# A change to a kernel

A Trainium2 kernel in raw Bass. Each change is traced through the code before it is run; then its result is given, and at the end why.

## The inputs

From the reference program:

~~~python
kernel_name = 'mk_conv_seq_d4_conv_nhwc768_r4_56dfe1'
~~~

The reference program's inputs, by name, type and shape:

~~~text
x: float32 [8, 16, 16, 192]
L0_conv_n1_w: float32 [192]
L0_conv_n1_b: float32 [192]
L0_conv_qkv_w: float32 [192, 576]
L0_conv_qkv_b: float32 [576]
L0_conv_proj_w: float32 [192, 192]
L0_conv_proj_b: float32 [192]
L0_conv_rel_pos_h: float32 [27, 16]
L0_conv_rel_pos_w: float32 [27, 16]
L0_conv_n2_w: float32 [192]
L0_conv_n2_b: float32 [192]
L0_conv_lin1_w: float32 [192, 768]
L0_conv_lin1_b: float32 [768]
L0_conv_lin2_w: float32 [768, 192]
L0_conv_lin2_b: float32 [192]
L1_conv_ln1_g: float32 [192]
L1_conv_ln1_b: float32 [192]
L1_conv_qkv_w: float32 [192, 576]
L1_conv_qkv_b: float32 [576]
L1_conv_proj_w: float32 [192, 192]
L1_conv_proj_b: float32 [192]
L1_conv_rel_pos_h: float32 [27, 16]
L1_conv_rel_pos_w: float32 [27, 16]
L1_conv_ln2_g: float32 [192]
L1_conv_ln2_b: float32 [192]
L1_conv_mlp_w1: float32 [192, 768]
L1_conv_mlp_b1: float32 [768]
L1_conv_mlp_w2: float32 [768, 192]
L1_conv_mlp_b2: float32 [192]
L2_conv_w1r: float32 [8, 24, 24]
L2_conv_w1i: float32 [8, 24, 24]
L2_conv_b1r: float32 [8, 24]
L2_conv_b1i: float32 [8, 24]
L2_conv_w2r: float32 [8, 24, 24]
L2_conv_w2i: float32 [8, 24, 24]
L2_conv_b2r: float32 [8, 24]
L2_conv_b2i: float32 [8, 24]
L3_conv_w1: float32 [2, 8, 24, 24]
L3_conv_b1: float32 [2, 8, 24]
L3_conv_w2: float32 [2, 8, 24, 24]
L3_conv_b2: float32 [2, 8, 24]
~~~

## The kernel

This version passes the check below. Parts that the changes do not touch are left out, as marked.

~~~python
import concourse.bass as bass
from concourse import mybir
from contextlib import ExitStack
F32 = mybir.dt.float32
F32R = mybir.dt.float32r
ALU = mybir.AluOpType
ACT = mybir.ActivationFunctionType
AX = mybir.AxisListType
B, HH, WW, C = 8, 16, 16, 192
PAIRS = B // 2
JOBS = 2 * PAIRS
WS = 14
NH, HD = 12, 16
HALF = WS // 2 * WS
WIN = WS * WS
TOK = 2 * HH * WW
CUT = TOK - 2 * WIN
CUT0 = 2 * WIN
PADS = WIN + 2
KEYS = TOK + PADS
CK = (CUT + PADS) // 3
G = 2
HG = NH // G
TILES = TOK // 128
RT = 2 * WS - 1
RK = WS * HG
MLP = 4 * C
MC = MLP // 128
QSCALE = HD ** -0.5
EPS = [1e-5, 1e-6]
BIG = -1.0e30
BIAS = 64
CLASS, NEG = 120, 126
UNITS = 9
HEADS = 4 * UNITS
EARLY = 12
LAST = UNITS - 1
FREQ = HH * (WW // 2 + 1)
FC = FREQ // 2
LAMBDA = 0.01
FWD = [1.0 / 16, 1.0]
INV = [1.0 / 16, 1.0 / 256]
def layer(n):
    return n // PAIRS
def pair(n):
    return n % PAIRS
def window(u):
    return u % 3
def slot(n, u):
    return (UNITS * n + u) % 4
def head(i):
    return 4 * (i // 12) + i % 4
def first_of_layer(n):
    return n % PAIRS == 0
def front_uses(n):
    pads = [["p0"], ["p1"]] if first_of_layer(n) else [[], []]
    uses = ["x0", "x1", "q0", "k0", "h0", "w0", "H0", "W0", *pads[0], "q1", "k1", *pads[1]]
    uses += ["h1", "w1", "H1", "W1", "v0", "v1", "v2"]
    return uses + ["t3"] if first_of_layer(n) else uses
FRONT = [(n, use) for n in range(JOBS) for use in front_uses(n)]
PROJ_BANK = (0, 1, 4, 2)
UP_BANK = (4, 3)
DOWN_BANK = (2, 3, 2, 4)
BIAS_ORDER = ("h a w", "w h a")
def front_bank(n, use):
    return 6 + FRONT.index((n, use)) % 2
def pieces(x, y, order="a h w"):
    sizes = dict(zip("ahw", (2, HH, WW)))
    a = y.rearrange(f"p ({order}) -> p a h w", **sizes)
    return [
        (x[:, 0:CUT0].rearrange("p (a h w) -> p a h w", a=2, h=WS), a[:, :, 0:WS, 0:WS]),
        (x[:, CUT0:CUT0 + 56].rearrange("p (a h w) -> p a h w", a=2, h=WS), a[:, :, 0:WS, WS:WW]),
        (x[:, CUT0 + 56:TOK].rearrange("p (a h w) -> p a h w", a=2, h=2), a[:, :, WS:HH, :]),
    ]
def build(nc, d):
    with ExitStack() as ctx:
        x_all = ctx.enter_context(nc.sbuf_tensor("x_all", [128, PAIRS, TILES, C], F32))
        bank = [ctx.enter_context(nc.psum_tensor(f"bank{i}", [128, 512], F32)) for i in range(8)]
        program(nc, d, x_all, bank, fourier_consts(nc, ctx))
def fourier_consts(nc, ctx):
    def sb(name, shape):
        return ctx.enter_context(nc.sbuf_tensor(name, shape, F32))
    fwd = sb("fwd", [128, 2, 2, FC])
    inv = sb("inv", [FC, 2, 2, 128])
    w1 = [sb(f"w1_{l}", [128, 4, 128]) for l in range(2)]
    w2 = [sb(f"w2_{l}", [128, 4, 96]) for l in range(2)]
    b1 = [sb(f"b1_{l}", [128, 4]) for l in range(2)]
    return fwd, inv, w1, w2, b1, ctx.enter_context(nc.semaphore("f_consts"))
def program(nc, d, x_all, bank, consts):
    with ExitStack() as ctx:
        def sb(name, shape, dtype=F32):
            return ctx.enter_context(nc.sbuf_tensor(name, shape, dtype))
        def sem(name):
            return ctx.enter_context(nc.semaphore(name))
# ... lines 95 to 117 left out
        PT = sb("PT", [128, 8, 2 * WIN])
# ... lines 119 to 130 left out
        with ExitStack() as first:
            q_aug = first.enter_context(nc.sbuf_tensor("q_aug", [128, NH, TOK], F32R))
            k_aug = first.enter_context(nc.sbuf_tensor("k_aug", [128, NH, KEYS], F32R))
        fold = [sb(f"fold{k}", [128, 2, 2, 4, 64]) for k in range(3)]
        y_out = sb("y_out", [128, TILES, C])
# ... lines 136 to 145 left out
        S = {k: sem(k) for k in names}
        PER = dict(stats1=1, stats2=1, aggr1=1, aggr2=1, veps1=1, veps2=1, rstd1=1, rstd2=1, xn1=1, xn2=1, xT_mm=2,
# ... lines 148 to 154 left out
        ld_static = sem("ld_static")
        ld_back = [sem(f"ld_back{l}") for l in range(2)]
        preset = sem("preset")
        static = sem("static")
        f_preset = sem("f_preset")
        sums = sem("sums")
        folded = sem("folded")
        stored = sem("stored")
        cls_done = sem("cls_done")
        cls_in = sem("cls_in")
        q_in = [sem(f"q_in{g}") for g in range(G)]
        k_in = [sem(f"k_in{g}") for g in range(G)]
        p_in = [sem(f"p_in{g}") for g in range(G)]
        neg_in = [sem(f"neg_in{k}") for k in range(4)]
        block = ctx.enter_context(nc.Block())
        PRESETS = 9
        F_PRESETS = 4 + 3
        Q_DMA, K_DMA, P_DMA = 16 * 8, 16 * 4, 16 * 4
        LD_FRONT, LD_BACK, LD_STATIC = 16 * 4, 16 * 7, 16 * 3
        def need(eng, name, n, k):
            if n >= 0:
                eng.wait_ge(S[name], n * PER[name] + k)
        def neg_count(n, u):
            U = UNITS * n + u
            return 16 * sum(1 if window(k % UNITS) == 2 else 2 for k in range(U % 4, U + 1, 4))
        def columns(u):
            return (CUT0, CUT) if window(u) == 2 else (WIN * window(u), WIN)
        def x(n):
            return x_all[:, pair(n), :, :]
        @block.sync
        def _(sp):
            def load(dst, src, done):
                sp.dma_start(dst, src).then_inc(done, 16)
            def load_x(p):
                load(x_all[:, p, :, :], d["x"][2 * p:2 * p + 2].rearrange("a h w c -> (a h w) c")
                     .rearrange("(t p) c -> p t c", p=128), ld_x[p])
            def load_front(l):
                load(affine[l][:, :, :], d["affine"][l], ld_front[l])
                load(w_qkv[l][0:96, :, :], d["qkv_w"][l].rearrange("(g p) n -> p g n", g=G), ld_front[l])
                load(w_qkv[l][96:97, 0, :], d["qkv_b"][l].rearrange("(a n) -> a n", a=1), ld_front[l])
                load(w_rel[l][:, :], d["rel"][l], ld_front[l])
            def load_back(l):
                load(w_proj[l][0:96, :, :], d["proj_w"][l].rearrange("(g p) n -> p g n", g=G), ld_back[l])
                load(w_proj[l][96:97, 0, :], d["proj_b"][l].rearrange("(a n) -> a n", a=1), ld_back[l])
                load(b_down[l][:, :], d["down_b"][l].rearrange("(a n) -> a n", a=1).broadcast_to([128, C]), ld_back[l])
                load(b_up[l][:, :], d["up_b"][l], ld_back[l])
                load(w_up[l][:, :, :], d["up_w"][l].rearrange("(g p) n -> p g n", g=G), ld_back[l])
                load(w_down[l][:, 0:3, :], d["down_w"][l].rearrange("(g p) n -> p g n", g=MC)[:, 0:3, :], ld_back[l])
                load(w_down[l][:, 3:6, :], d["down_w"][l].rearrange("(g p) n -> p g n", g=MC)[:, 3:6, :], ld_back[l])
            def send_keys(n, g):
                need(sp, "st_mm", n - 1, 4 * (6 if g == 0 else UNITS))
                need(sp, "k_lo", n, g + 1)
                for z in range(2):
                    for r in (z, z + 2):
                        load(k_aug[r:BIAS:4, HG * g:HG * g + HG, 0:TOK].bitcast(F32), st_k[:, g, z, :].bitcast(F32), k_in[g])
            def send_pads(n, g):
                if first_of_layer(n):
                    sp.wait_ge(S["p_lo"], 2 * layer(n) + g + 1)
                    for z in range(2):
                        for r in (z, z + 2):
                            load(k_aug[r:BIAS:4, HG * g:HG * g + HG, TOK:KEYS].bitcast(F32),
                                 st_p[:, g, z, :].bitcast(F32), p_in[g])
            def send_queries(n, g):
                need(sp, "st_mm", n - 1, 4 * (6 if g == 0 else UNITS))
                need(sp, "q_lo", n, g + 1)
                for z in range(2):
                    for r in (2 * z, 2 * z + 1):
                        load(q_aug[r:BIAS:4, HG * g:HG * g + HG, :].bitcast(F32), st_q[:, g, z, :].bitcast(F32), q_in[g])
            def send_bias(n, g, a):
                need(sp, "st_mm", n - 1, 4 * (6 if g == 0 else UNITS))
                need(sp, "r_lo", n, 2 * g + a + 1)
                for z in range(2):
                    load(q_aug[BIAS + 2 * a + z:CLASS:4, HG * g:HG * g + HG, :].bitcast(F32), st_r[:, g, a, z, :].bitcast(F32), q_in[g])
            load_x(0)
            load(ident[:, :], d["ident"], ld_static)
            load(cls[:, :], d["q_class"], ld_static)
            load(k_static[64:128, :], d["k_static"], ld_static)
            load_front(0)
            load_x(1)
            load_back(0)
            for p in (2, 3):
                load_x(p)
            sp.wait_ge(cls_done, 1)
            load(q_aug[CLASS:CLASS + 6, :, :].bitcast(F32), cls_r[:, :].bitcast(F32).unsqueeze(1).to_broadcast([6, NH, TOK]), cls_in)
            def send(n):
                for g in range(G):
                    send_queries(n, g)
                    send_keys(n, g)
                    send_bias(n, g, 0)
                    send_bias(n, g, 1)
                    send_pads(n, g)
            send(0)
            for n in range(JOBS):
                if n + 1 < JOBS:
                    send(n + 1)
                if n == 0:
                    load_front(1)
                if n == 1:
                    load_back(1)
                if n == 2:
                    load(fwd[:, :, :, :], d["fwd"], f_consts)
                    load(inv[:, :, :, :], d["inv"], f_consts)
                    for l in range(2):
                        load(w1[l][:, :, :], d["fw1"][l], f_consts)
                        load(w2[l][:, :, :], d["fw2"][l], f_consts)
                        load(b1[l][:, :], d["fb1"][l], f_consts)
            for i in range(PAIRS):
                sp.wait_ge(S["unfolded"], 2 * i + 2)
                load(d["out"][2 * i:2 * i + 2].rearrange("a h w c -> (a h w) c").rearrange("(t p) c -> p t c", p=128),
                     y_out[:, :, :], stored)
            sp.wait_ge(stored, 16 * PAIRS)
        @block.tensor
        def _(pe):
            t_ = nc.tensor
            pe.wait_ge(preset, PRESETS)
            pe.wait_ge(ld_static, LD_STATIC)
            def front_free(n, use):
# ... lines 272 to 280 left out
                elif kind == "p":
                    pe.wait_ge(S["p_lo"], 2 * layer(m) + j + 1)
                elif kind in "hw":
                    need(pe, "rt_copy", m, 2 * j + "hw".index(kind) + 1)
# ... lines 285 to 288 left out
                else:
                    pe.wait_ge(S["t_copy"], layer(m) + 1)
            def transpose_x(n):
                need(pe, "xn1", n, 1)
                for g in range(G):
                    front_free(n, f"x{g}")
                    b = bank[front_bank(n, f"x{g}")]
                    for t in range(TILES):
                        last = t_.transpose(b[0:96, 128 * t:128 * t + 128], xn[:, 0, t, 96 * g:96 * g + 96], ident[:, :])
                    last.then_inc(S["xT_mm"], 1)
# ... lines 299 to 311 left out
            def queries_in(n, g, first, count):
                project(n, f"q{g}", 0, 0, first, count, TOK // 2, "q_mm")
            def keys_in(n, g, first, count):
                project(n, f"k{g}", 0, C, first, count, TOK // 2, "k_mm")
            def pads_in(n, g):
                project(n, f"p{g}", TOK, C, 0, 2, PADS, "p_mm")
            def bias(n, g, a, lo, hi):
                l = layer(n)
                use = f"{'hw'[a]}{g}"
                if lo == 0:
                    front_free(n, use)
                    need(pe, "q_nat", n, g + 1)
                b = bank[front_bank(n, use)]
                for k in range(lo, hi):
                    at = a * RT * HG + (WS - 1 - k % WS) * HG
                    last = t_.matmul(b[32 * (k % 4):32 * (k % 4) + 32, RK * (k // 4):RK * (k // 4) + RK],
                                     q_nat[:, g, 32 * k:32 * k + 32] if a == 0 else q_nat[:, g, k:TOK:WW], w_rel[l][:, at:at + RK], start=True, stop=True)
                if hi == HH:
                    last.then_inc(S["r_tok"], 1)
            def transpose_bias(n, g, a):
                use = f"{'HW'[a]}{g}"
                front_free(n, use)
                need(pe, "rt_copy", n, 2 * g + a + 1)
                b = bank[front_bank(n, use)]
                for k in range(4):
                    last = t_.transpose(b[0:RK, 128 * k:128 * k + 128], rt[:, a, RK * k:RK * k + RK], ident[:, :])
                last.then_inc(S["r_mm"], 1)
            def value_tile(n, use, k, t):
                l = layer(n)
                c0, rows = (HALF * t, HALF) if t < 4 else (CUT0 + CK * (t - 4), CK)
                for g in range(G):
                    ins = t_.matmul(bank[front_bank(n, use)][0:rows, C * k:C * k + C], xT[0:97 - g, g, c0:c0 + rows],
                                    w_qkv[l][0:97 - g, g, 2 * C:3 * C], start=(g == 0), stop=(g == 1))
                return ins
            def values_in(n, j):
                front_free(n, f"v{j}")
                for k in range(2):
                    last = value_tile(n, f"v{j}", k, 2 * j + k)
                last.then_inc(S["v_mm"], 1)
            def pad_values_in(n):
                front_free(n, "t3")
                value_tile(n, "t3", 0, 6).then_inc(S["t_mm"], 1)
            def scores(n, i):
                u, h = i // 4, head(i)
                g = h // HG
                if i in (0, 14):
                    pe.wait_ge(k_in[g], K_DMA * (n + 1))
                    pe.wait_ge(q_in[g], Q_DMA * (n + 1))
                    pe.wait_ge(p_in[g], P_DMA * (layer(n) + 1))
                if n == 0 and i == 0:
                    pe.wait_ge(static, 2)
                    pe.wait_ge(cls_in, 16)
                if i >= 2:
                    need(pe, "max", n, i - 1)
                else:
                    need(pe, "max", n - 1, HEADS - 1 + i)
                    need(pe, "x1", n - 1, 4)
                b = bank[i % 2]
                c, m = columns(u)
                if window(u) == 2:
                    last = t_.matmul(b[0:CUT, 0:CUT + PADS], q_aug[0:NEG, h, c:c + m], k_aug[0:NEG, h, c:KEYS],
                                     start=True, stop=True)
                else:
                    for r in range(2):
                        last = t_.matmul(b[0:HALF, WIN * r:WIN * r + WIN], q_aug[0:NEG, h, c + HALF * r:c + HALF * r + HALF],
                                         k_aug[0:NEG, h, c:c + WIN], start=True, stop=True)
# ... lines 378 to 406 left out
            def values(n, u, k):
                c, m = columns(u)
                rows, count, t0 = (CK, 3, 4) if window(u) == 2 else (HALF, 2, 2 * window(u))
                if k == 0:
                    need(pe, "exp", n, 4 * u + 4)
                    if u == 0:
                        need(pe, "v_copy", n, 3)
                        pe.wait_ge(S["t_copy"], layer(n) + 1)
                        need(pe, "out", n - 1, 4)
                    if u >= 1:
# ... lines 417 to 425 left out
            def transpose_o(n, hg):
                need(pe, "o_copy", n, 3 * hg + 3)
                if hg >= 1:
                    need(pe, "o_tok", n, hg)
                else:
                    need(pe, "o_tok", n - 1, 3)
                need(pe, "negT", n, min(3 * hg + 7, UNITS))
                for t in range(TILES):
                    last = t_.transpose(bank[5][:, 128 * t:128 * t + 128], o_nat[:, hg % 2, 128 * t:128 * t + 128], ident[:, :])
                last.then_inc(S["ot_mm"], 1)
            def transpose_out(n):
                need(pe, "o_tok", n, 3)
                need(pe, "exp", n, HEADS)
                for g in range(G):
                    for t in range(TILES):
                        last = t_.transpose(bank[2 + g][0:96, 128 * t:128 * t + 128], o_tok[:, t, 96 * g:96 * g + 96], ident[:, :])
                    last.then_inc(S["oT_mm"], 1)
            def project_out(n, t):
                l = layer(n)
                if t == 0:
                    need(pe, "oT_dve", n, 1)
                    need(pe, "oT_act", n, 1)
                    need(pe, "max", n, HEADS)
                    pe.wait_ge(ld_back[l], LD_BACK)
                for g in range(G):
                    last = t_.matmul(bank[PROJ_BANK[t]][:, 0:C], yT[0:97 - g, g, 128 * t:128 * t + 128],
                                     w_proj[l][0:97 - g, g, :], start=(g == 0), stop=(g == 1))
                last.then_inc(S["proj"], 1)
            def transpose_y(n):
                need(pe, "xn2", n, 1)
                for g in range(G):
                    for t in range(TILES):
                        last = t_.transpose(bank[2 + g][0:96, 128 * t:128 * t + 128], xn[:, 1, t, 96 * g:96 * g + 96], ident[:, :])
                    last.then_inc(S["x2_mm"], 1)
# ... lines 460 to 470 left out
            def down(n, t, f):
                l = layer(n)
                if t == 0 and f == 0:
                    need(pe, "gelu", n, MC)
                if t == 2 and f == 0:
                    need(pe, "out", n, 1)
                ins = t_.matmul(bank[DOWN_BANK[t]][:, 0:C], hidden[:, f, 128 * t:128 * t + 128],
                                w_down[l][:, f, :], start=(f == 0), stop=(f == MC - 1))
                if f == MC - 1:
                    ins.then_inc(S["down"], 1)
            def early_scores(n, i):
                scores(n, i)
                if i % 4 == 0 and i:
                    transpose_max(n, i // 4 - 1)
            transpose_x(0)
            pe.wait_ge(ld_front[0], LD_FRONT)
            queries_in(0, 0, 0, 4)
            keys_in(0, 0, 0, 4)
            for a in range(2):
                bias(0, 0, a, 0, HH)
            for a in range(2):
                transpose_bias(0, 0, a)
            pads_in(0, 0)
            queries_in(0, 1, 0, 4)
            keys_in(0, 1, 0, 4)
            pads_in(0, 1)
            for a in range(2):
                bias(0, 1, a, 0, HH)
            for i in range(EARLY):
# ... lines 500 to 510 left out
            for n in range(JOBS):
                more = n + 1 < JOBS
                for u in range(UNITS):
                    for e in range(4):
# ... lines 515 to 524 left out
                        if more:
                            if (u, e) == (0, 0):
                                transpose_x(n + 1)
                                pe.wait_ge(ld_front[layer(n + 1)], LD_FRONT)
                            if u in (1, 2) and e in (0, 3):
                                queries_in(n + 1, 0, 2 * (u - 1) + e // 3, 1)
                            if u in (3, 4) and e in (0, 3):
                                keys_in(n + 1, 0, 2 * (u - 3) + e // 3, 1)
                            if u in (5, 6) and e in (0, 3):
                                bias(n + 1, 0, u - 5, 8 * (e // 3), 8 * (e // 3) + 8)
                            if u == 7 and e in (0, 3):
                                transpose_bias(n + 1, 0, e // 3)
                            if (u, e) == (8, 0) and first_of_layer(n + 1):
                                pads_in(n + 1, 0)
                            if u == 8 and e in (0, 3):
                                queries_in(n + 1, 1, e // 3, 1)
                if more:
                    queries_in(n + 1, 1, 2, 2)
                for k in range(3):
# ... lines 544 to 619 left out
        def _(pool):
# ... lines 621 to 628 left out
            def rsqrt(n, k):
                need(pool, f"veps{k}", n, 1)
                need(pool, f"xn{k}", n - 1, 1)
                g_.tensor_tensor(rstd[:, k - 1, :], veps[:, k - 1, :], half_pow[:, :], ALU.pow).then_inc(S[f"rstd{k}"], 1)
            def sum_q(n, g):
                need(pool, "q_lo", n, g + 1)
                need(pool, "r_mm", n - 1, 2 * g + 2)
                hi, lo = (st_q[:, g, z, :].bitcast(F32) for z in range(2))
                for (a, y), (b, _) in zip(pieces(hi, q_nat[:, g, :], "h a w"), pieces(lo, q_nat[:, g, :], "h a w")):
                    last = g_.tensor_tensor(y, a, b, ALU.add)
                last.then_inc(S["q_nat"], 1)
            def add_down_bias(n):
                need(pool, "xn2", n, 1)
                pool.wait_ge(ld_back[layer(n)], LD_BACK)
                g_.tensor_tensor(x(n), x(n), b_down[layer(n)][:, :].unsqueeze(1).to_broadcast([128, TILES, C]), ALU.add)\
                    .then_inc(S["x1b"], 1)
            def normalise(n):
                need(pool, "rstd1", n, 1)
                need(pool, "xT_mm", n - 1, 2)
                for t in range(TILES):
                    last = g_.tensor_scalar(xn[:, 0, t, :], x(n)[:, t, :], moments[:, 0, t, 0:1], rstd[:, 0, t:t + 1],
                                            ALU.subtract, ALU.mult)
                last.then_inc(S["xn1"], 1)
# ... lines 652 to 661 left out
                    last.then_inc(folded, 1)
            def unfold_output(i):
                need(pool, "fold", 2 * i + 1, 2)
                if i:
                    pool.wait_ge(stored, 16 * i)
                for c, op in enumerate((ALU.add, ALU.subtract)):
                    for a in range(2):
                        last = g_.tensor_tensor(y_out[:, 2 * a + c, :].rearrange("p (g e) -> p g e", g=4),
                                                channels(fold[2], 0, a), channels(fold[2], 1, a), op)
                    last.then_inc(S["unfolded"], 1)
            rsqrt(0, 1)
            sum_q(0, 0)
            sum_q(0, 1)
            rsqrt(1, 1)
            normalise(1)
            for n in range(JOBS):
                if n + 1 < JOBS:
                    sum_q(n + 1, 0)
                    sum_q(n + 1, 1)
                else:
                    need(pool, "st_mm", n, HEADS)
                    need(pool, "out", PAIRS, 4)
                    fold_input(0)
                rsqrt(n, 2)
# ... lines 686 to 696 left out
        def _(dve):
# ... lines 698 to 702 left out
            def moments_of(n, k):
                for t in range(TILES):
                    last = v.bn_aggr(moments[:, k - 1, t, :], stats[:, k - 1, t, :])
                last.then_inc(S[f"aggr{k}"], 1)
                need(dve, f"aggr{k}", n, 1)
                need(dve, f"rstd{k}", n - 1, 1)
                v.tensor_scalar(veps[:, k - 1, :], moments[:, k - 1, :, 1], EPS[layer(n)], None, ALU.add)\
                    .then_inc(S[f"veps{k}"], 1)
            def norm_stats(n):
                if n < PAIRS:
                    dve.wait_ge(ld_x[n], 16)
                else:
                    need(dve, "out", n - PAIRS, 4)
                for t in range(TILES):
                    last = v.bn_stats(stats[:, 0, t, :], x(n)[:, t, :])
                last.then_inc(S["stats1"], 1)
                need(dve, "stats1", n, 1)
                need(dve, "xn1", n - 1, 1)
                moments_of(n, 1)
            def add_projection(n):
                for step in range(TILES + 1):
                    if step < TILES:
                        add_proj(n, step)
                    if step >= 1:
                        need(dve, "x1", n, step)
                        last = v.bn_stats(stats[:, 1, step - 1, :], x(n)[:, step - 1, :])
                last.then_inc(S["stats2"], 1)
                need(dve, "stats2", n, 1)
                moments_of(n, 2)
            def normalise(n, k):
                need(dve, f"rstd{k}", n, 1)
                need(dve, ["xT_mm", "x2_mm"][k - 1], n - 1, 2)
                for t in range(TILES):
                    last = v.tensor_scalar(xn[:, k - 1, t, :], x(n)[:, t, :], moments[:, k - 1, t, 0:1],
                                           rstd[:, k - 1, t:t + 1], ALU.subtract, ALU.mult)
                last.then_inc(S[f"xn{k}"], 1)
            def place_x(n):
                l = layer(n)
                need(dve, "xT_mm", n, 1)
                need(dve, "v_mm", n - 1, 3)
                dve.wait_ge(ld_front[l], LD_FRONT)
                for dst, src in pieces(xT[0:96, 0, 0:TOK], bank[front_bank(n, "x0")][0:96, :]):
                    last = v.tensor_scalar(dst, src, affine[l][:, 0, 0:1], affine[l][:, 1, 0:1], ALU.mult, ALU.add)
                last.then_inc(S["xT_dve"], 1)
            def q_low(n, g):
                need(dve, "q_hi", n, g + 1)
                v.tensor_tensor(st_q[:, g, 1, :], bank[front_bank(n, f"q{g}")][0:96, :], st_q[:, g, 0, :].bitcast(F32),
                                ALU.subtract).then_inc(S["q_lo"], 1)
            def k_low(n, g):
                need(dve, "k_hi", n, g + 1)
                v.scalar_tensor_tensor(out=st_k[:, g, 1, :], in0=bank[front_bank(n, f"k{g}")][0:96, :], scalar=QSCALE,
                                       in1=st_k[:, g, 0, :].bitcast(F32), op0=ALU.mult, op1=ALU.subtract)\
                    .then_inc(S["k_lo"], 1)
            def p_low(n, g):
                dve.wait_ge(S["p_hi"], 2 * layer(n) + g + 1)
                v.scalar_tensor_tensor(out=st_p[:, g, 1, :], in0=bank[front_bank(n, f"p{g}")][0:96, 0:PADS], scalar=QSCALE,
                                       in1=st_p[:, g, 0, :].bitcast(F32), op0=ALU.mult, op1=ALU.subtract)\
                    .then_inc(S["p_lo"], 1)
            def r_low(n, g, a):
                need(dve, "r_hi", n, 2 * g + a + 1)
                src = bank[front_bank(n, f"{'HW'[a]}{g}")][0:RK, :]
                for (lo, s), (hi, _) in zip(pieces(st_r[:, g, a, 1, :], src, BIAS_ORDER[a]),
                                            pieces(st_r[:, g, a, 0, :].bitcast(F32), src, BIAS_ORDER[a])):
                    last = v.tensor_tensor(lo, s, hi, ALU.subtract)
                last.then_inc(S["r_lo"], 1)
# ... lines 768 to 779 left out
            def copy_max(n, u):
                need(dve, "nt_mm", n, u + 1)
                if u >= 4:
                    dve.wait_ge(neg_in[slot(n, u)], neg_count(n, u - 4))
                elif n >= 1:
                    dve.wait_ge(neg_in[slot(n, u)], neg_count(n - 1, u + UNITS - 4))
                rows, m = (4, CUT) if window(u) == 2 else (8, HALF)
                v.tensor_copy(negT[0:rows, slot(n, u), 0:m], bank[5][0:rows, 0:m]).then_inc(S["negT"], 1)
            def divide(n, hg):
                need(dve, "ot_mm", n, hg + 1)
                if hg == 0:
                    need(dve, "oT_mm", n - 1, 2)
                o = bank[5][:, :].rearrange("p (t e m) -> p t e m", t=TILES, e=4)
                v.reciprocal(inv_sum[:, hg % 2, :, :], o[:, :, :, HD]).then_inc(S["inv_sum"], 1)
                need(dve, "inv_sum", n, hg + 1)
                v.tensor_tensor(o_tok[:, :, 64 * hg:64 * hg + 64].rearrange("p t (e c) -> p t e c", e=4), o[:, :, :, 0:HD],
                                inv_sum[:, hg % 2, :, :].unsqueeze(3).to_broadcast([128, TILES, 4, HD]), ALU.mult)\
                    .then_inc(S["o_tok"], 1)
            def copy_oT(n):
                need(dve, "oT_mm", n, 1)
                v.tensor_copy(yT[0:96, 0, :], bank[2][0:96, :]).then_inc(S["oT_dve"], 1)
            def add_proj(n, t):
                need(dve, "proj", n, t + 1)
                v.tensor_tensor(x(n)[:, t, :], bank[PROJ_BANK[t]][:, 0:C], x(n)[:, t, :], ALU.add)\
                    .then_inc(S["x1"], 1)
            def place_y(n):
                l = layer(n)
                need(dve, "x2_mm", n, 1)
                v.tensor_scalar(yT[0:96, 0, :], bank[2][0:96, :], affine[l][:, 2, 0:1], affine[l][:, 3, 0:1],
                                ALU.mult, ALU.add).then_inc(S["x2_dve"], 1)
            def add_mlp(n, t):
                need(dve, "down", n, t + 1)
                if t == 0:
                    need(dve, "x1b", n, 1)
                v.tensor_tensor(x(n)[:, t, :], bank[DOWN_BANK[t]][:, 0:C], x(n)[:, t, :], ALU.add)\
                    .then_inc(S["out"], 1)
            def early_max(n, i):
                row_max(n, i)
                if i % 4 == 0 and i:
                    copy_max(n, i // 4 - 1)
            dve.wait_ge(ld_static, LD_STATIC)
            v.tensor_copy(cls_r[:, :], cls[:, :]).then_inc(cls_done, 1)
            norm_stats(0)
            normalise(0, 1)
            place_x(0)
            v.tensor_copy(k_aug[64:128, HG:NH, :], k_static[64:128, :].unsqueeze(1).to_broadcast([64, HG, KEYS]))\
                .then_inc(static, 1)
            q_low(0, 0)
            k_low(0, 0)
            r_low(0, 0, 0)
            r_low(0, 0, 1)
            p_low(0, 0)
            q_low(0, 1)
            k_low(0, 1)
            p_low(0, 1)
            for i in range(EARLY):
                early_max(0, i)
                if i == 3:
                    r_low(0, 1, 0)
                if i == 7:
                    r_low(0, 1, 1)
            norm_stats(1)
            for n in range(JOBS):
                more = n + 1 < JOBS
                for u in range(UNITS):
                    for e in range(4):
                        i = 4 * u + EARLY + e
                        if i < HEADS:
# ... lines 848 to 850 left out
                        if more:
                            if (u, e) == (0, 1):
                                place_x(n + 1)
                            if (u, e) == (3, 2):
                                q_low(n + 1, 0)
                            if (u, e) == (5, 2):
                                k_low(n + 1, 0)
                            if (u, e) == (7, 3):
                                r_low(n + 1, 0, 0)
                            if (u, e) == (8, 2):
                                r_low(n + 1, 0, 1)
                                if first_of_layer(n + 1):
                                    p_low(n + 1, 0)
                    if u >= 4 and u % 3 == 1:
                        divide(n, u // 3 - 1)
                if more:
                    q_low(n + 1, 1)
                divide(n, 2)
                if more:
                    k_low(n + 1, 1)
                    if first_of_layer(n + 1):
                        p_low(n + 1, 1)
# ... lines 873 to 896 left out
            for i in range(PAIRS):
                for l in range(2):
# ... lines 899 to 906 left out
                    for k in (1, 3):
                        need(dve, "mix1", n, k + 1)
                        v.tensor_scalar(o1[:, k, :, :].rearrange("p a f -> p (a f)"), bank[4 + k][:, 0:2 * FREQ],
                                        b1[l][:, k:k + 1], 0.0, ALU.add, ALU.max).then_inc(S["relu_dve"], 1)
                    for k in range(4):
                        c, a = k // 2, k % 2
                        need(dve, "over", n, k + 1)
                        v.scalar_tensor_tensor(out=o2[:, c, :, a, :],
                                               in0=bank[k][0:FC, 0:2 * C].rearrange("p (z c) -> p z c", z=2),
                                               scalar=LAMBDA, in1=over[:, k, :].rearrange("p (z c) -> p z c", z=2),
                                               op0=ALU.add, op1=ALU.min).then_inc(S["o2"], 1)
                    if l == 1 and i:
                        dve.wait_ge(S["unfolded"], 2 * i)
                    for p in range(2):
                        need(dve, "inv", n, p + 1)
                        for a in range(2):
                            last = v.scalar_tensor_tensor(out=channels(fold[l + 1], p, a),
                                                          in0=bank[4 + p][:, a * C:(a + 1) * C]
                                                          .rearrange("p (g e) -> p g e", g=4), scalar=INV[l],
                                                          in1=channels(fold[l], p, a), op0=ALU.mult, op1=ALU.add)
                        last.then_inc(S["fold"], 1)
        @block.scalar
        def _(act):
            s = nc.scalar
            def place_x(n):
                l = layer(n)
                need(act, "xT_mm", n, 2)
                need(act, "v_mm", n - 1, 3)
                act.wait_ge(ld_front[l], LD_FRONT)
                for dst, src in pieces(xT[0:96, 1, 0:TOK], bank[front_bank(n, "x1")][0:96, :]):
                    last = s.activation(dst, src, ACT.Identity, bias=affine[l][:, 1, 1:2], scale=affine[l][:, 0, 1:2])
                last.then_inc(S["xT_act"], 1)
            def q_high(n, g):
                need(act, "q_mm", n, g + 1)
                need(act, "q_nat", n - 1, g + 1)
                if n:
                    act.wait_ge(q_in[g], Q_DMA * n)
                s.activation(st_q[:, g, 0, :], bank[front_bank(n, f"q{g}")][0:96, :], ACT.Copy).then_inc(S["q_hi"], 1)
            def k_high(n, g):
                need(act, "k_mm", n, g + 1)
                if n:
                    act.wait_ge(k_in[g], K_DMA * n)
                s.activation(st_k[:, g, 0, :], bank[front_bank(n, f"k{g}")][0:96, :], ACT.Copy, scale=QSCALE)\
                    .then_inc(S["k_hi"], 1)
            def p_high(n, g):
                act.wait_ge(S["p_mm"], 2 * layer(n) + g + 1)
                if n:
                    act.wait_ge(p_in[g], P_DMA)
                s.activation(st_p[:, g, 0, :], bank[front_bank(n, f"p{g}")][0:96, 0:PADS], ACT.Copy, scale=QSCALE)\
                    .then_inc(S["p_hi"], 1)
            def copy_rt(n, g, a):
                need(act, "r_tok", n, 2 * g + a + 1)
                if g:
                    need(act, "r_mm", n, 2 * g + a - 1)
                else:
                    need(act, "r_mm", n - 1, 3 + a)
                s.activation(rt[:, a, :], bank[front_bank(n, f"{'hw'[a]}{g}")][:, 0:4 * RK], ACT.Copy)\
                    .then_inc(S["rt_copy"], 1)
            def r_high(n, g, a):
                need(act, "r_mm", n, 2 * g + a + 1)
                if n:
                    act.wait_ge(q_in[g], Q_DMA * n)
                for dst, src in pieces(st_r[:, g, a, 0, :], bank[front_bank(n, f"{'HW'[a]}{g}")][0:RK, :], BIAS_ORDER[a]):
                    last = s.activation(dst, src, ACT.Copy)
                last.then_inc(S["r_hi"], 1)
            def copy_v(n, j):
                need(act, "v_mm", n, j + 1)
                need(act, "pv", n - 1, UNITS)
                rows = HALF if j < 2 else CK
                s.activation(v_aug[0:rows, 2 * j:2 * j + 2, :, 0:HD], bank[front_bank(n, f"v{j}")][0:rows, 0:2 * C]
                             .rearrange("p (t h c) -> p t h c", t=2, c=HD), ACT.Copy).then_inc(S["v_copy"], 1)
            def copy_pads(n):
                act.wait_ge(S["t_mm"], layer(n) + 1)
                need(act, "pv", n - 1, UNITS)
                s.activation(v_aug[:, 6, :, 0:HD], bank[front_bank(n, "t3")][0:CK, 0:C].rearrange("p (h c) -> p h c", c=HD),
                             ACT.Copy).then_inc(S["t_copy"], 1)
            def exps(n, i):
                u = i // 4
                need(act, "st_mm", n, i + 1)
                if i % 4 == 0:
                    if u >= 2:
                        need(act, "pv", n, u - 1)
                    elif u == 0:
                        need(act, "down", n - 1, 4)
                rows, m = (CK, 3 * CUT) if window(u) == 2 else (HALF, 2 * WIN)
                s.activation(PT[0:rows, i % 8, 0:m], bank[2 + i % 2][0:rows, 0:m], ACT.Exp).then_inc(S["exp"], 1)
            def copy_o(n, u):
                hg = u // 3
                need(act, "pv", n, u + 1)
                if u % 3 == 0:
                    if hg >= 2:
                        need(act, "ot_mm", n, hg - 1)
                    else:
                        need(act, "ot_mm", n - 1, 3 - hg)
                p = pieces(bank[4][:, :], o_nat[:, hg % 2, :])
                if window(u) == 2:
                    for src, dst in p[1:]:
                        last = s.activation(dst, src, ACT.Copy)
                else:
                    src, dst = p[0]
                    last = s.activation(dst[:, window(u)], src[:, window(u)], ACT.Copy)
                last.then_inc(S["o_copy"], 1)
            def copy_oT(n):
                need(act, "oT_mm", n, 2)
                s.activation(yT[0:96, 1, :], bank[3][0:96, :], ACT.Copy).then_inc(S["oT_act"], 1)
            def place_y(n):
                l = layer(n)
                need(act, "x2_mm", n, 2)
                s.activation(yT[0:96, 1, :], bank[3][0:96, :], ACT.Identity, bias=affine[l][:, 3, 1:2],
                             scale=affine[l][:, 2, 1:2]).then_inc(S["x2_act"], 1)
            def gelu(n, f):
                need(act, "up", n, f + 1)
                s.activation(hidden[:, f, :], bank[UP_BANK[f % 2]][:, :], ACT.Gelu, bias=b_up[layer(n)][:, f:f + 1])\
                    .then_inc(S["gelu"], 1)
            def send_max(n, u):
                need(act, "negT", n, u + 1)
                c, m = columns(u)
                h = 4 * (u // 3)
                if window(u) == 2:
                    act.dma_start(q_aug[NEG:NEG + 1, h:h + 4, c:c + m].bitcast(F32), negT[0:4, slot(n, u), 0:m].bitcast(F32))\
                        .then_inc(neg_in[slot(n, u)], 16)
                else:
                    for r in range(2):
                        act.dma_start(q_aug[NEG:NEG + 1, h:h + 4, c + HALF * r:c + HALF * r + HALF].bitcast(F32),
                                      negT[4 * r:4 * r + 4, slot(n, u), 0:HALF].bitcast(F32))\
                            .then_inc(neg_in[slot(n, u)], 16)
            def warm(function):
                s.activation(spare[:, 1:2], spare[:, 0:1], function)
            act.wait_ge(preset, PRESETS)
            act.wait_ge(ld_static, LD_STATIC)
            s.activation(k_aug[64:128, 0:HG, :], k_static[64:128, :].unsqueeze(1).to_broadcast([64, HG, KEYS]), ACT.Copy)\
                .then_inc(static, 1)
            place_x(0)
            act.wait_ge(cls_in, 16)
            for g in range(G):
                q_high(0, g)
                k_high(0, g)
                if g == 1:
                    p_high(0, 1)
                for a in range(2):
                    copy_rt(0, g, a)
                for a in range(2):
                    r_high(0, g, a)
                if g == 0:
                    p_high(0, 0)
            for j in range(3):
                copy_v(0, j)
            copy_pads(0)
            act.wait_ge(static, 2)
            act.wait_ge(cls_done, 1)
            warm(ACT.Exp)
            send_max(0, 0)
            send_max(0, 1)
            for n in range(JOBS):
                more = n + 1 < JOBS
                for u in range(UNITS):
                    for e in range(4):
                        exps(n, 4 * u + e)
                        if e == 2 and u + 2 < UNITS:
                            send_max(n, u + 2)
                        if e == 3 and u >= 1:
                            copy_o(n, u - 1)
                        if more:
# ... lines 1070 to 1073 left out
                            if (u, e) == (5, 0):
                                k_high(n + 1, 0)
                            if (u, e) == (5, 3):
                                copy_rt(n + 1, 0, 0)
                            if (u, e) == (6, 3):
                                copy_rt(n + 1, 0, 1)
                            if (u, e) == (7, 1):
                                r_high(n + 1, 0, 0)
                            if (u, e) == (8, 0):
                                r_high(n + 1, 0, 1)
                                if first_of_layer(n + 1):
                                    p_high(n + 1, 0)
                if more:
                    q_high(n + 1, 1)
                copy_o(n, LAST)
                if more:
                    k_high(n + 1, 1)
                    if first_of_layer(n + 1):
                        p_high(n + 1, 1)
                    copy_rt(n + 1, 1, 0)
                    copy_rt(n + 1, 1, 1)
# ... lines 1095 to 1100 left out
                if more:
                    copy_v(n + 1, 1)
                act.wait_ge(ld_back[layer(n)], LD_BACK)
                place_y(n)
                if more:
# ... lines 1106 to 1114 left out
            for u in range(UNITS - 4, UNITS):
                act.wait_ge(neg_in[slot(JOBS - 1, u)], neg_count(JOBS - 1, u))
            for i in range(PAIRS):
                for l in range(2):
# ... lines 1119 to 1128 left out
                        s.activation(o1[:, k, :, :].rearrange("p a f -> p (a f)"), bank[4 + k][:, 0:2 * FREQ],
                                     ACT.Relu, bias=b1[l][:, k:k + 1]).then_inc(S["relu_act"], 1)
                    for k in range(4):
                        need(act, "mix2", n, k + 1)
                        s.activation(over[:, k, :], bank[k][0:FC, 0:2 * C], ACT.Relu, bias=neg_lambda[:, :])\
                            .then_inc(S["over"], 1)
def channels(f, p, a):
    return f[:, p, a, :, 0:48]
def kernel(**inputs):
    import numpy as np
    import concourse.bacc as bacc
    from concourse.bass_utils import run_bass_kernel_spmd
    def get(name):
        return np.asarray(inputs[name])
    at = np.arange(TOK).reshape(2, HH, WW)
    order = np.concatenate([at[:, :WS, :WS].ravel(), at[:, :WS, WS:].ravel(), at[:, WS:, :].ravel()])
    def by_channel(w):
        q, k, v = np.split(w, 3, axis=-1)
        turn = [z.reshape(-1, G, HG, HD).transpose(0, 1, 3, 2).reshape(w.shape[0], C) for z in (q, k)]
        return np.concatenate(turn + [v], axis=-1)
    def rel_blocks(name):
        out = np.zeros((HD, HG, 2, RT, HG), np.float32)
        for axis, part in enumerate("hw"):
            r = get(f"{name}_rel_pos_{part}")[::-1]
            for h in range(HG):
                out[:, h, axis, :, h] = r.T
        return out.reshape(96, 2 * RT * HG)
    def blocks(r, i, size):
        out = np.zeros((128, 4, 2 * size), np.float32)
        for b in range(8):
            g, at = b // 2, 24 * (b % 2)
            for row, col, w in ((0, 0, r), (64, 0, i), (0, size, i), (64, size, r)):
                out[row + at:row + at + 24, g, col + at:col + at + 24] = w[b]
        return out
    pos = order % 256
    py, px = pos // WW, pos % WW
# ... lines 1165 to 1190 left out
    L = ("L0_conv", "L1_conv")
# ... lines 1192 to 1218 left out
    arrays.update(ident=np.eye(128, dtype=np.float32), k_static=k_static, q_class=q_class, fwd=fwd, inv=inv)
    arrays = {k: np.ascontiguousarray(a, np.float32) for k, a in arrays.items()}
    nc = bacc.Bacc("TRN2", target_bir_lowering=False, num_devices=1)
    d = {k: nc.dram_tensor(f"in_{k}", a.shape, F32, kind="ExternalInput").ap() for k, a in arrays.items()}
    d["out"] = nc.dram_tensor("out", (B, HH, WW, C), F32, kind="ExternalOutput").ap()
# ... lines 1224 to 1227 left out
~~~

## The check

Each version is built for the chip and then run in the instruction-level simulator with its race detector on. The run must end, and the outputs must be finite and agree with the reference within bounds. A version can fail by a data race, a semaphore race, a deadlock, NaN or inf, wrong values, a read of memory that it has not written, or a refusal by the build. The simulator fills memory that was never written with NaN and refuses most reads of bytes that still belong to an earlier tile.

## Change 1, to the kernel above

~~~diff
--- before.py
+++ after.py
@@ -54,7 +54,7 @@
     return n % PAIRS == 0
 def front_uses(n):
     pads = [["p0"], ["p1"]] if first_of_layer(n) else [[], []]
-    uses = ["x0", "x1", "q0", "k0", "h0", "w0", "H0", "W0", *pads[0], "q1", "k1", *pads[1]]
+    uses = ["x0", "x1", "q0", "k0", "h0", "w0", *pads[0], "H0", "W0", "q1", "k1", *pads[1]]
     uses += ["h1", "w1", "H1", "W1", "v0", "v1", "v2"]
     return uses + ["t3"] if first_of_layer(n) else uses
 FRONT = [(n, use) for n in range(JOBS) for use in front_uses(n)]
@@ -160,6 +160,8 @@
         sums = sem("sums")
         folded = sem("folded")
         stored = sem("stored")
+        stored_act = sem("stored_act")
+        unfolded_dve = sem("unfolded_dve")
         cls_done = sem("cls_done")
         cls_in = sem("cls_in")
         q_in = [sem(f"q_in{g}") for g in range(G)]
@@ -179,6 +181,8 @@
             return 16 * sum(1 if window(k % UNITS) == 2 else 2 for k in range(U % 4, U + 1, 4))
         def columns(u):
             return (CUT0, CUT) if window(u) == 2 else (WIN * window(u), WIN)
+        def out_tiles(i):
+            return d["out"][2 * i:2 * i + 2].rearrange("a h w c -> (a h w) c").rearrange("(t p) c -> p t c", p=128)
         def x(n):
             return x_all[:, pair(n), :, :]
         @block.sync
@@ -231,9 +235,6 @@
             load(k_static[64:128, :], d["k_static"], ld_static)
             load_front(0)
             load_x(1)
-            load_back(0)
-            for p in (2, 3):
-                load_x(p)
             sp.wait_ge(cls_done, 1)
             load(q_aug[CLASS:CLASS + 6, :, :].bitcast(F32), cls_r[:, :].bitcast(F32).unsqueeze(1).to_broadcast([6, NH, TOK]), cls_in)
             def send(n):
@@ -244,6 +245,9 @@
                     send_bias(n, g, 1)
                     send_pads(n, g)
             send(0)
+            load_back(0)
+            for p in (2, 3):
+                load_x(p)
             for n in range(JOBS):
                 if n + 1 < JOBS:
                     send(n + 1)
@@ -260,8 +264,8 @@
                         load(b1[l][:, :], d["fb1"][l], f_consts)
             for i in range(PAIRS):
                 sp.wait_ge(S["unfolded"], 2 * i + 2)
-                load(d["out"][2 * i:2 * i + 2].rearrange("a h w c -> (a h w) c").rearrange("(t p) c -> p t c", p=128),
-                     y_out[:, :, :], stored)
+                tiles = TILES if i + 1 < PAIRS else 2
+                load(out_tiles(i)[:, 0:tiles, :], y_out[:, 0:tiles, :], stored)
             sp.wait_ge(stored, 16 * PAIRS)
         @block.tensor
         def _(pe):
@@ -357,7 +361,6 @@
                 if i in (0, 14):
                     pe.wait_ge(k_in[g], K_DMA * (n + 1))
                     pe.wait_ge(q_in[g], Q_DMA * (n + 1))
-                    pe.wait_ge(p_in[g], P_DMA * (layer(n) + 1))
                 if n == 0 and i == 0:
                     pe.wait_ge(static, 2)
                     pe.wait_ge(cls_in, 16)
@@ -368,6 +371,8 @@
                     need(pe, "x1", n - 1, 4)
                 b = bank[i % 2]
                 c, m = columns(u)
+                if i in (8, 22):
+                    pe.wait_ge(p_in[g], P_DMA * (layer(n) + 1))
                 if window(u) == 2:
                     last = t_.matmul(b[0:CUT, 0:CUT + PADS], q_aug[0:NEG, h, c:c + m], k_aug[0:NEG, h, c:KEYS],
                                      start=True, stop=True)
@@ -488,9 +493,9 @@
             keys_in(0, 0, 0, 4)
             for a in range(2):
                 bias(0, 0, a, 0, HH)
+            pads_in(0, 0)
             for a in range(2):
                 transpose_bias(0, 0, a)
-            pads_in(0, 0)
             queries_in(0, 1, 0, 4)
             keys_in(0, 1, 0, 4)
             pads_in(0, 1)
@@ -534,7 +539,7 @@
                                 bias(n + 1, 0, u - 5, 8 * (e // 3), 8 * (e // 3) + 8)
                             if u == 7 and e in (0, 3):
                                 transpose_bias(n + 1, 0, e // 3)
-                            if (u, e) == (8, 0) and first_of_layer(n + 1):
+                            if (u, e) == (6, 3) and first_of_layer(n + 1):
                                 pads_in(n + 1, 0)
                             if u == 8 and e in (0, 3):
                                 queries_in(n + 1, 1, e // 3, 1)
@@ -665,15 +670,15 @@
                 if i:
                     pool.wait_ge(stored, 16 * i)
                 for c, op in enumerate((ALU.add, ALU.subtract)):
-                    for a in range(2):
+                    for a in range(2 if i + 1 < PAIRS else 1):
                         last = g_.tensor_tensor(y_out[:, 2 * a + c, :].rearrange("p (g e) -> p g e", g=4),
                                                 channels(fold[2], 0, a), channels(fold[2], 1, a), op)
                     last.then_inc(S["unfolded"], 1)
             rsqrt(0, 1)
             sum_q(0, 0)
-            sum_q(0, 1)
             rsqrt(1, 1)
             normalise(1)
+            sum_q(0, 1)
             for n in range(JOBS):
                 if n + 1 < JOBS:
                     sum_q(n + 1, 0)
@@ -822,13 +827,14 @@
             norm_stats(0)
             normalise(0, 1)
             place_x(0)
+            norm_stats(1)
+            q_low(0, 0)
+            k_low(0, 0)
             v.tensor_copy(k_aug[64:128, HG:NH, :], k_static[64:128, :].unsqueeze(1).to_broadcast([64, HG, KEYS]))\
                 .then_inc(static, 1)
-            q_low(0, 0)
-            k_low(0, 0)
+            p_low(0, 0)
             r_low(0, 0, 0)
             r_low(0, 0, 1)
-            p_low(0, 0)
             q_low(0, 1)
             k_low(0, 1)
             p_low(0, 1)
@@ -838,7 +844,6 @@
                     r_low(0, 1, 0)
                 if i == 7:
                     r_low(0, 1, 1)
-            norm_stats(1)
             for n in range(JOBS):
                 more = n + 1 < JOBS
                 for u in range(UNITS):
@@ -855,12 +860,12 @@
                                 q_low(n + 1, 0)
                             if (u, e) == (5, 2):
                                 k_low(n + 1, 0)
+                            if (u, e) == (7, 1) and first_of_layer(n + 1):
+                                p_low(n + 1, 0)
                             if (u, e) == (7, 3):
                                 r_low(n + 1, 0, 0)
                             if (u, e) == (8, 2):
                                 r_low(n + 1, 0, 1)
-                                if first_of_layer(n + 1):
-                                    p_low(n + 1, 0)
                     if u >= 4 and u % 3 == 1:
                         divide(n, u // 3 - 1)
                 if more:
@@ -925,6 +930,12 @@
                                                           .rearrange("p (g e) -> p g e", g=4), scalar=INV[l],
                                                           in1=channels(fold[l], p, a), op0=ALU.mult, op1=ALU.add)
                         last.then_inc(S["fold"], 1)
+            need(dve, "fold", JOBS - 1, 2)
+            dve.wait_ge(stored, 16 * (PAIRS - 1))
+            for c, op in enumerate((ALU.add, ALU.subtract)):
+                last = v.tensor_tensor(y_out[:, 2 + c, :].rearrange("p (g e) -> p g e", g=4),
+                                       channels(fold[2], 0, 1), channels(fold[2], 1, 1), op)
+            last.then_inc(unfolded_dve, 1)
         @block.scalar
         def _(act):
             s = nc.scalar
@@ -1033,30 +1044,32 @@
             def warm(function):
                 s.activation(spare[:, 1:2], spare[:, 0:1], function)
             act.wait_ge(preset, PRESETS)
+            warm(ACT.Exp)
             act.wait_ge(ld_static, LD_STATIC)
             s.activation(k_aug[64:128, 0:HG, :], k_static[64:128, :].unsqueeze(1).to_broadcast([64, HG, KEYS]), ACT.Copy)\
                 .then_inc(static, 1)
             place_x(0)
-            act.wait_ge(cls_in, 16)
             for g in range(G):
                 q_high(0, g)
                 k_high(0, g)
                 if g == 1:
                     p_high(0, 1)
+                else:
+                    act.wait_ge(cls_in, 16)
                 for a in range(2):
                     copy_rt(0, g, a)
+                if g == 0:
+                    p_high(0, 0)
                 for a in range(2):
                     r_high(0, g, a)
-                if g == 0:
-                    p_high(0, 0)
-            for j in range(3):
-                copy_v(0, j)
-            copy_pads(0)
             act.wait_ge(static, 2)
             act.wait_ge(cls_done, 1)
-            warm(ACT.Exp)
+            copy_v(0, 0)
             send_max(0, 0)
+            copy_v(0, 1)
             send_max(0, 1)
+            copy_v(0, 2)
+            copy_pads(0)
             for n in range(JOBS):
                 more = n + 1 < JOBS
                 for u in range(UNITS):
@@ -1077,12 +1090,12 @@
                                 copy_rt(n + 1, 0, 0)
                             if (u, e) == (6, 3):
                                 copy_rt(n + 1, 0, 1)
+                            if (u, e) == (7, 0) and first_of_layer(n + 1):
+                                p_high(n + 1, 0)
                             if (u, e) == (7, 1):
                                 r_high(n + 1, 0, 0)
                             if (u, e) == (8, 0):
                                 r_high(n + 1, 0, 1)
-                                if first_of_layer(n + 1):
-                                    p_high(n + 1, 0)
                 if more:
                     q_high(n + 1, 1)
                 copy_o(n, LAST)
@@ -1132,6 +1145,9 @@
                         need(act, "mix2", n, k + 1)
                         s.activation(over[:, k, :], bank[k][0:FC, 0:2 * C], ACT.Relu, bias=neg_lambda[:, :])\
                             .then_inc(S["over"], 1)
+            act.wait_ge(unfolded_dve, 1)
+            act.dma_start(out_tiles(PAIRS - 1)[:, 2:4, :], y_out[:, 2:4, :]).then_inc(stored_act, 16)
+            act.wait_ge(stored_act, 16)
 def channels(f, p, a):
     return f[:, p, a, :, 0:48]
 def kernel(**inputs):
~~~

### Trace

1. The diff, hunk by hunk.
 - `front_uses`: `p0` goes ahead of `H0`, `W0`; banks 6 and 7 by index parity.
 - New semaphores `stored_act`, `unfolded_dve`; new helper `out_tiles`.
 - SP: `load_back(0)` and `load_x(2)`, `load_x(3)` go behind `send(0)`; the last store covers tiles 0:2 of `y_out`.
 - PE: the `p_in` wait goes from i in (0, 14) to (8, 22); `pads_in` goes ahead of `transpose_bias`, in the main loop from (8,0) to (6,3).
 - Pool: the last `unfold_output` does a = 0 only; `sum_q(0, 1)` follows `normalise(1)`.
 - DVE: `norm_stats(1)` earlier, the `k_static` copy later, `p_low` earlier; an extra a = 1 unfold at the end.
 - ACT: `warm` earlier, the `cls_in` wait later, `p_high` earlier, `copy_v` interleaved with `send_max`, an extra store at the end.

2. Bank rotation. For n = 0 the indices are x0 0, x1 1, q0 2, k0 3, h0 4, w0 5, p0 6, H0 7, W0 8, q1 9, k1 10, p1 11. So p0 takes bank 6 after h0, H0 takes bank 7 after w0, W0 takes bank 6 after p0, q1 takes bank 7 after H0, and k1 takes bank 6 after W0. The list length is unchanged, so later jobs keep their parity. `front_free` is partly left out; of its printed branches, the one for h/w waits `rt_copy` and the one for p waits `p_lo`, each the last reader of that use. PE issues the uses in list order: prologue `bias`, `pads_in`, `transpose_bias`, `queries_in(0, 1, ...)`; main loop bias a=1 ends at (6,3), pads come on the next lines at (6,3), H0 at (7,0), W0 at (7,3), q1 at (8,0). List and issue order agree.

3. Can the prologue lock? PE p0 needs `rt_copy` 1, from ACT `copy_rt(0,0,0)`, which follows `cls_in`. That load follows `sp.wait_ge(cls_done, 1)`, and DVE increments `cls_done` in its first work. PE `bias` needs `q_nat` 1, from Pool `sum_q(0, 0)`, after `q_lo` 1. DVE reaches `q_low` after `norm_stats(1)`, which needs `ld_x[1]` (queued before the `cls_done` wait) and `rstd1` 1, from Pool's first call `rsqrt(0, 1)`. Bias w0 needs `k_lo`; DVE gives it before `p_low`.
 ACT then does both `copy_rt`, then `p_high(0, 0)` on `p_mm` 1. DVE does `p_low`; PE, after H0 on `rt_copy` 2, gets `p_lo` 1 for W0. ACT `r_high`, DVE `r_low` follow in the same order; q1 needs `r_lo` 1, k1 needs `r_lo` 2. No cycle.

4. DVE `norm_stats(1)` ahead of `q_low`: is a buffer still read? `need(dve, "xn1", n - 1, 1)` orders the moments overwrite after `normalise(0, 1)`. `need(dve, "rstd1", 0, 1)`, written `need(dve, f"rstd{k}", n - 1, 1)`, covers `veps`. Pool `rsqrt(1, 1)` waits `veps1` 2 and `xn1` 1. Pool `normalise(1)` waits `xT_mm` 2 before it overwrites `xn[:, 0]`, so PE's transposes of job 0 are done. `xn1` reaches 1 by DVE and 2 by Pool, the second ordered behind the first through `rstd1`. `sum_q(0, 1)` on `q_lo` 2 needs nothing behind it on Pool.

5. The moved `p_in` wait. Units 0 and 1 use k columns c:c+WIN, at most 392, below TOK = 512; pads are columns 512:710. Unit 2 is i = 8..11, heads 0..3, g = 0, and i = 8 waits `p_in[0]`. Unit 5 is i = 20..23, heads 4..7: i = 20, 21 are g = 0, and i = 22 is head 6, g = 1, waiting `p_in[1]`. Unit 8 comes later. The wait sits before the window-2 matmul. `scores_T` is left out; scores run EARLY = 12 ahead in the printed schedule. SP's send order gives `p_in[0]` before any g = 1 transfer, so i = 8 cannot wait on i = 8's successors: SP's wait for DVE's `r_low(0,1,0)` at i = 3 is behind `send_pads(0, 0)`.
 The layer-1 pad overwrite at n = 4: `send_pads` follows `send_keys` on SP, which waited `st_mm` of job 3 to 24 (g = 0) or 36. Units 0..5 hold heads 0..7, so all g = 0 reads are past. An earlier `p_lo` opens nothing.

6. Main loop for n+1 = 4. PE (6,3) p0 needs `rt_copy` of h0, from ACT (5,3). PE (7,0) H0 now needs w0's copy, from ACT (6,3), where `exps(n, 27)` and `copy_o(n, 5)` come first. `copy_o(n, 5)` needs `pv` 6; `values` is partly left out with its call positions. `values(n, 5, 0)` needs `exp` 24 and `o_copy` 5, both from ACT (5,3), so an issue during unit 6 is free; the exact position is unseen. PE (7,3) W0 needs `p_lo`, from DVE (7,1), from ACT `p_high` at (7,0) on PE (6,3). DVE there has i = 41, above HEADS, and `divide(n, 1)` comes only after u = 7. q1 at (8,0) needs `r_lo` for H0 from DVE (7,3), after ACT (7,1). This is earlier than the old wait, since q1 used to follow W0. `st_p` reuse still waits `p_in[g]` at P_DMA.

7. ACT `copy_v` between `send_max` calls. Could PE need `copy_v(0, 1)` before it issues `transpose_max(0, 0)`? v1's bank follows W1, whose `r_lo` 4 comes from DVE after `early_max(0, 7)`; that needs PE's scores 7, past the `transpose_max` at i = 4. t3 needs v1's copy, which needs only `negT` 1. v2 needs v0's copy. `copy_v(0, 2)` behind `negT` 2 is needed by `values` and job 1's front, both later than the transpose at i = 8. Nothing waits in a ring.

8. Overlays. The `cls_in` wait now stands after `q_high` and `k_high`, and the `k_static` copy after `k_low`. If `cls_r` shared bytes with `st_q` or `st_k`, `q_high` or `k_high` would overwrite a live DMA source; the declarations (lines 95 to 117 and 119 to 130) are left out, so this is not settled by print. Placement right before `copy_rt` keeps `rt`, `st_p`, `st_r` safe. `static` 2 and `cls_done` still precede `exps` and now also `copy_v`. PE's `static` 2 and `cls_in` waits at i = 0 stay. `warm` still follows `preset` and touches only `spare`.

9. SP's later loads: `send(0)` needs `r_lo` 4 at most, which requires no back weight. `ld_back` and `ld_x` waits guard each user.

10. The tail. DVE waits `need(dve, "fold", JOBS - 1, 2)`, the same n = 7 that Pool uses for i = 3. `stored` 48 means all three earlier stores: each was issued after Pool had waited the one before, and the fourth needs `unfolded` 8, behind Pool's own wait for 48. So no mixed increments. Pool writes tiles 0, 1 from a = 0; DVE writes tiles 2, 3 from a = 1. Pool still gives two `unfolded` increments. SP stores 0:2, ACT stores 2:4 after `unfolded_dve` 1, set on the last DVE write; the Trainium skill's ScalarE/VectorE queue rule (PSUM page) makes that queue strict FIFO. ACT may issue DMAs, as its HWDGE rules state, and waits the full 16. `fold[2]`, `y_out` slices are [128, 4, 48] at partition 0, legal for two SBUF inputs.

11. Weighing: no failing line was found. The riskiest new access is the layer-1 W0 transpose into p0's bank, closed by the `p_lo` wait and its PE-ACT-DVE chain. What stays open is the unseen overlay of `cls_r` and the position of `values`. Forecast: the version should pass.

Verdict before the run: it passes the check (chance of passing: 83 in 100).

### Result

The version passed the check. It also gave the right result on a Trainium2 chip.

## Why change 1 passed

A near version failed with a data race:

~~~text
RaceCondition: Single-core race (core 0)
READ(k_aug) without proper synchronization with prior op WRITE(k_aug) that updates p_in1 to 16, but this READ only waited on p_in1 >= 0. The prior op is SDMA packets on HWDGE queue of SP (qSPDynamicHW) engines 0,1,2,3,4,5,6,7,8,9,10,11,12,13,14,15 (#38 on engine 0).
Prior Instruction I-101 :  SP DMACopy wait:S[p_lo]>=2 out=[dt.float32@k_aug_set+4772:[[34080, 16], [710, 6], [1, 198]]] in=[dt.float32@st_p_set+396:[[792, 96], [1, 1], [1, 198]]] queue=qSPDynamicHW mode=Copy oob_is_err=True cce_op=AluOpType.bypass single_packet=False ant_dge_precooked=False  update:S[p_in1]+=16
[cut]
~~~

From that version to this one:

~~~diff
--- before.py
+++ after.py
@@ -372,5 +372,5 @@
                 b = bank[i % 2]
                 c, m = columns(u)
-                if i in (8, 20):
+                if i in (8, 22):
                     pe.wait_ge(p_in[g], P_DMA * (layer(n) + 1))
                 if window(u) == 2:
~~~

The place most easily broken is the moved `p_in` wait in `scores`. `pe.wait_ge(p_in[g], P_DMA * (layer(n) + 1))` now runs only at `if i in (8, 22)`, with `g = h // HG`. Only window 2 reads pad columns, through `k_aug[0:NEG, h, c:KEYS]`; windows 0 and 1 end at column 392, below TOK = 512. The first window-2 scores are i = 8..11, heads 0..3, g = 0. The next are i = 20..23, heads 4..7: i = 20 and 21 are heads 4 and 5, still g = 0, and i = 22 is head 6, the first with g = 1. So (8, 22) waits once for each semaphore before its group's pads are read.

The near version had `if i in (8, 20):`. At i = 20 g is 0, so `p_in[0]` is waited twice and `p_in[1]` never. The message shows that: the read of `k_aug` "only waited on p_in1 >= 0" after SP's I-101, which fills the last 198 columns of six heads from `st_p`. The reader is cut from the message; it is likely the head-6 matmul at i = 22. The rule, that a reader waits on the DMA's full count, is in the message and in the Trainium skill's DMA page.

The trace in hindsight. The forecast was right. Step 5 decided it: it mapped i = 20, 21 to g = 0 and i = 22 to g = 1, exactly the difference that the near version's message exposes.

Step 10 holds as well: Pool waits `stored` 16 * i before it unfolds pair i, and SP's store i waits `unfolded` 2 * i + 2, so each store after the first is issued behind the one before, and a count of 48 means all three.

The result settles, in the simulator and for the output on the chip, the doubts on left-out lines: the `cls_r` overlay (step 8), the place of `values` (step 6), and `front_free` and `scores_T` (steps 2 and 5).

To carry over. When a wait indexed by a group moves to chosen loop trips, compute the group at each trip and check that every group's semaphore is waited before that group's first read of the transferred columns.
